# A change to a kernel

A Trainium2 kernel in Tile for eight cores. Each change is traced through the code before it is run; then its result is given, and at the end why.

## The inputs

From the reference program:

~~~python
kernel_name = 'mk_seq_postln_d1_jaxref_r8_41ce86'
_drawn_inputs = setup_float32
def setup_float32(seed: int=0):
    np.random.seed(seed)
    _w = jnp.asarray
    def _L0_attn_setup():
        import jax, jax.numpy as jnp
        import numpy as np
        HEADS = 16
        DIM_HEAD = 64
        B, T, C = (4, 256, 128)
        def apply_rope(x):
            d = x.shape[-1]
            seq_len = x.shape[1]
            inv_freq = 1.0 / 10000.0 ** (jnp.arange(0, d, 2, dtype=jnp.float32) / d)
            pos = jnp.arange(seq_len, dtype=jnp.float32)
            ang = pos[:, None] * inv_freq[None, :]
            sin = jnp.sin(ang)[None]
            cos = jnp.cos(ang)[None]
            x1, x2 = (x[..., 0::2], x[..., 1::2])
            rot = jnp.stack([x1 * cos - x2 * sin, x1 * sin + x2 * cos], axis=-1)
            return rot.reshape(x.shape)
        key = jax.random.key(0)
        ks = jax.random.split(key, 6)
        inner = HEADS * DIM_HEAD
        w = 0.02
        return {'x': jax.random.normal(ks[0], (B, T, C), dtype=jnp.float32), 'Wq': jax.random.normal(ks[1], (C, inner), dtype=jnp.float32) * w, 'Wk': jax.random.normal(ks[2], (C, inner), dtype=jnp.float32) * w, 'Wv': jax.random.normal(ks[3], (C, inner), dtype=jnp.float32) * w, 'Wo': jax.random.normal(ks[4], (inner, C), dtype=jnp.float32) * w, 'bo': jnp.zeros((C,), dtype=jnp.float32)}
    _L0_attn_in = _L0_attn_setup()
    def _L0_ffn_setup():
        import jax, jax.numpy as jnp
        import numpy as np
        B, S, H, E, K, I = (4, 256, 128, 8, 2, 512)
        GATE_EPS = 1e-06
        LN_EPS = 1e-05
        key = jax.random.key(0)
        k0, k1, k2, k3 = jax.random.split(key, 4)
        x = jax.random.normal(k0, (B, S, H), jnp.float32)
        gate_w = jax.random.normal(k1, (E, H), jnp.float32) * np.float32(np.sqrt(2.0 / (H + E)))
        expert_bias = jnp.zeros((E,), jnp.float32)
        w_up = jax.random.normal(k2, (E, I, H), jnp.float32) * np.float32(np.sqrt(2.0 / (H + I)))
        w_down = jax.random.normal(k3, (E, H, I), jnp.float32) * np.float32(np.sqrt(2.0 / (H + I)))
        return {'x': x, 'gate_w': gate_w, 'expert_bias': expert_bias, 'w_up': w_up, 'w_down': w_down}
    _L0_ffn_in = _L0_ffn_setup()
    _d = {'L0_attn_x': _L0_attn_in['x'], 'L0_attn_Wq': _L0_attn_in['Wq'], 'L0_attn_Wk': _L0_attn_in['Wk'], 'L0_attn_Wv': _L0_attn_in['Wv'], 'L0_attn_Wo': _L0_attn_in['Wo'], 'L0_attn_bo': _L0_attn_in['bo'], 'L0_ffn_gate_w': _L0_ffn_in['gate_w'], 'L0_ffn_expert_bias': _L0_ffn_in['expert_bias'], 'L0_ffn_w_up': _L0_ffn_in['w_up'], 'L0_ffn_w_down': _L0_ffn_in['w_down']}
    _x0 = _d['L0_attn_x']
    _d['L0_attn_x'] = jax.random.normal(jax.random.fold_in(jax.random.key(0), 1), (8, 512, 128), dtype=_x0.dtype)
    del _x0
    return _d
def setup_float32(seed=0):
    import zlib
    import numpy as np
    out = dict(_drawn_inputs(seed))
    spreads = {'L0_attn_bo': (0.0, 0.1), 'L0_ffn_expert_bias': (0.0, 0.1)}
    factors = {'L0_attn_Wq': 8.0, 'L0_attn_Wk': 8.0}
    for name, (base, spread) in spreads.items():
        noise = np.random.default_rng([zlib.crc32(name.encode()), seed]).standard_normal(out[name].shape)
        drawn = base * np.exp(spread * noise) if base else spread * noise
        out[name] = jnp.asarray(drawn.astype(out[name].dtype))
    for name, factor in factors.items():
        out[name] = (out[name] * factor).astype(out[name].dtype)
    return out
def setup_inputs():
    return {k: jnp.asarray(v).astype(jnp.bfloat16) for k, v in setup_float32(0).items()}
~~~

## The kernel

This version passes the check below.

~~~python
import contextlib
import ml_dtypes
import numpy as np
from concourse import bass, mybir
BF = mybir.dt.bfloat16
F32 = mybir.dt.float32
ACT = mybir.ActivationFunctionType
OP = mybir.AluOpType
ALL = [list(range(8))]
ET = mybir.EngineType
COMPUTE = (ET.PE, ET.Activation, ET.DVE, ET.Pool)
def input_shard_spec():
    s = ("core_a", "core_b", "hbm")
    return {
        "L0_attn_x": (s, None, None),
        "L0_ffn_w_up": (s, None, None),
        "L0_ffn_w_down": (s, None, None),
    }
def kernel(tc, ins, outs):
    nc = tc.nc
    T, C, H, D, E, I = 512, 128, 16, 64, 8, 512
    out = outs[0]
    NWARM = 9
    f = np.arange(32, dtype=np.float64)
    ang = np.arange(T, dtype=np.float64)[None, :] * (1.0 / 10000.0 ** (2 * f / D))[:, None]
    co = np.tile(np.repeat(np.cos(ang), 2, axis=0), (2, 1))
    si = np.tile(np.repeat(np.sin(ang), 2, axis=0) * np.tile([[-1.0], [1.0]], (32, 1)), (2, 1))
    tab = np.concatenate([co, si], axis=1)
    tab_d = nc.inline_tensor(tab.astype(ml_dtypes.bfloat16), name="rope_tab")
    id_d = nc.inline_tensor(np.eye(128, dtype=np.float32), name="ident")
    idb_d = nc.inline_tensor(np.eye(128).astype(ml_dtypes.bfloat16), name="identb")
    with (
        tc.sbuf_pool(name="const", bufs=1) as cp,
        tc.sbuf_pool(name="work", bufs=4) as wp,
        tc.psum_pool(name="ps_w", bufs=4) as psw,
        tc.manual_schedule(engines=set(COMPUTE)),
        contextlib.ExitStack() as tail,
        contextlib.ExitStack() as attn_psum,
    ):
        pss = attn_psum.enter_context(tc.psum_pool(name="ps_s", bufs=2))
        x_t = cp.tile([128, 2, 2, C], BF, name="x_t")
        nc.sync.dma_start(out=x_t[:], in_=ins["L0_attn_x"][0].rearrange("(a p n) d -> p a n d", a=2, n=2))
        idb = cp.tile([128, 128], BF, name="idb")
        nc.scalar.dma_start(out=idb[:], in_=idb_d[:, :])
        wq = cp.tile([128, 1024], BF, name="wq")
        wk = cp.tile([128, 1024], BF, name="wk")
        wv = cp.tile([128, 1024], BF, name="wv")
        cs = cp.tile([128, 2, T], BF, name="cs")
        nc.sync.dma_start(out=wq[:, 0:256], in_=ins["L0_attn_Wq"][:, 0:256])
        nc.scalar.dma_start(out=cs[:], in_=tab_d[:, :].rearrange("p (a t) -> p a t", a=2))
        nc.sync.dma_start(out=wk[:, 0:256], in_=ins["L0_attn_Wk"][:, 0:256])
        nc.sync.dma_start(out=wq[:, 256:1024], in_=ins["L0_attn_Wq"][:, 256:1024])
        nc.sync.dma_start(out=wk[:, 256:1024], in_=ins["L0_attn_Wk"][:, 256:1024])
        nc.sync.dma_start(out=wv[:], in_=ins["L0_attn_Wv"][:, :])
        wu_n = cp.tile([128, 4, 128], BF, name="wu_n")
        nc.sync.dma_start(out=wu_n[:], in_=ins["L0_ffn_w_up"][0].rearrange("(p c) h -> p c h", c=4))
        wd_n = cp.tile([128, 512], BF, name="wd_n")
        nc.sync.dma_start(out=wd_n[:], in_=ins["L0_ffn_w_down"][0])
        wo = cp.tile([128, 8, C], BF, name="wo")
        nc.sync.dma_start(out=wo[:], in_=ins["L0_attn_Wo"][:, :].rearrange("(g p) c -> p g c", p=128))
        gw = cp.tile([8, 128], BF, name="gw")
        nc.sync.dma_start(out=gw[:], in_=ins["L0_ffn_gate_w"][:, :])
        bo = cp.tile([1, C], BF, name="bo")
        nc.sync.dma_start(out=bo[:], in_=ins["L0_attn_bo"][:].unsqueeze(0))
        eb_b = cp.tile([128, E], BF, name="eb_b")
        nc.sync.dma_start(out=eb_b[:], in_=ins["L0_ffn_expert_bias"][:].partition_broadcast(128))
        idf = cp.tile([128, 128], F32, name="idf")
        nc.sync.dma_start(out=idf[:], in_=id_d[:, :])
        nc.scalar.preload_act_table(ACT.Exp)
        warm = cp.tile([128, 512], BF, name="warm")
        nc.vector.memset(warm[:], 0.0)
        vA = cp.tile([128, 4, H, D + 1], BF, name="vA")
        nc.gpsimd.memset(vA[:, :, :, D : D + 1], 1.0)
        one_row = cp.tile([1, 128], BF, name="one_row")
        nc.gpsimd.memset(one_row[:], 1.0)
        mhalf = cp.tile([128, 2], F32, name="mhalf")
        nc.gpsimd.memset(mhalf[:], -0.5)
        wqs = cp.tile([128, 512], BF, name="wqs")
        wks = cp.tile([128, 512], BF, name="wks")
        def swap(copy, w, ws, lo, hi):
            copy(
                ws[:, lo:hi].rearrange("c (f two) -> c f two", two=2),
                w[:, lo:hi].rearrange("c (f two) -> c f two", two=2)[:, :, ::-1],
            )
        swap(nc.scalar.copy, wq, wqs, 0, 256)
        swap(nc.vector.tensor_copy, wk, wks, 0, 256)
        tri = cp.tile([128, 128], BF, name="tri")
        nc.gpsimd.memset(tri[:], 0.0)
        nc.gpsimd.affine_select(
            tri[:], tri[:], pattern=[[1, 128]], compare_op=OP.is_ge, fill=-1e30, base=0, channel_multiplier=-1
        )
        swap(nc.gpsimd.tensor_copy, wk, wks, 256, 512)
        swap(nc.gpsimd.tensor_copy, wq, wqs, 256, 512)
        warm_ps = psw.tile([128, 512], F32, name="w")
        for i in range(NWARM):
            nc.tensor.matmul(warm_ps[:], warm[:, 0:128], warm[:])
        xT = cp.tile([128, T], BF, name="xT")
        for a in range(2):
            xT_ps = psw.tile([128, 2, 128], BF, name="w")
            for n in range(2):
                nc.tensor.transpose(xT_ps[:, n, :], x_t[:, a, n, :], idb[:])
            (nc.scalar.copy if a else nc.vector.tensor_copy)(
                xT[:, a * 256 : a * 256 + 256].rearrange("c (p n) -> c p n", n=2), xT_ps[:].rearrange("c n p -> c p n")
            )
        mine = cp.tile([128, 1024], BF, name="mine")
        every = [cp.tile([128, 8, 256], BF, name=f"every{i}") for i in range(4)]
        def turn_weights():
            wu_ps = psw.tile([128, 1024], BF, name="w")
            for c in range(4):
                nc.tensor.transpose(wu_ps[:, c * 128 : (c + 1) * 128], wu_n[:, c, :], idb[:])
            wdv = wd_n[:].rearrange("h (p c) -> h c p", c=4)
            for c in range(4):
                nc.tensor.transpose(wu_ps[:, 512 + c * 128 : 512 + (c + 1) * 128], wdv[:, c, :], idb[:])
            nc.vector.tensor_copy(mine[:], wu_ps[:])
        def send_weights(i):
            with tc.collective(replica_groups=ALL, shared_outs=[every[i][:]], sems=1) as cc:
                (recv,) = cc.sems
                inc = cc.remote_dma_broadcast_einops(
                    every[i][:], mine[:, i * 256 : i * 256 + 256], remote_sem=recv, repeat="R p f -> S p R f"
                )
                cc.wait_inc(recv, inc, acquire=[every[i][:]])
        gwT = cp.tile([128, 8], F32, name="gwT")
        def small_prep():
            gw_ps = psw.tile([128, 8], BF, name="w")
            nc.tensor.transpose(gw_ps[:], gw[:], idb[:8, :8])
            nc.vector.tensor_copy(gwT[:], gw_ps[:])
        def make_v(c, n):
            v_ps = psw.tile([128, 512], F32, name="w")
            nc.tensor.matmul(v_ps[:], xT[:, c * 128 : (c + 1) * 128], wv[:, n * 512 : (n + 1) * 512])
            yield
            nc.scalar.copy(vA[:, c, n * 8 : n * 8 + 8, 0:D], v_ps[:].rearrange("p (h d) -> p h d", d=D))
        qk = [cp.tile([128, 2, T], BF, name=f"qk{g}") for g in range(8)]
        rot = {(nm, g): qk[g][:, i, :] for i, nm in enumerate("qk") for g in range(8)}
        def make_qk(g, hf, evac, adder):
            ts = slice(hf * 256, hf * 256 + 256)
            ps = psw.tile([128, 2, 256], F32, name="w")
            for i, w in enumerate((wq, wk)):
                nc.tensor.matmul(ps[:, i, :], w[:, g * 128 : (g + 1) * 128], xT[:, ts])
            yield
            r = wp.tile([128, 4, 256], BF, name="r4", bufs=6)
            evac(r[:, 0:2, :], ps[:])
            for i in range(2):
                nc.sync.dma_start(out=r[i:128:2, 2:4, :], in_=r[1 - i : 128 : 2, 0:2, :])
            yield
            m = wp.tile([128, 4, 256], BF, name="m4")
            nc.vector.tensor_mul(
                m[:].rearrange("p (a i) t -> p a i t", i=2),
                r[:].rearrange("p (a i) t -> p a i t", i=2),
                cs[:, :, ts].unsqueeze(2).to_broadcast([128, 2, 2, 256]),
            )
            adder.tensor_add(qk[g][:, :, ts], m[:, 0:2, :], m[:, 2:4, :])
        def make_rot(nm, g, hf, via_act, pool_add):
            w, ws = (wq, wqs) if nm == "q" else (wk, wks)
            ts = slice(hf * 256, hf * 256 + 256)
            ps = psw.tile([128, 2, 256], F32, name="w")
            wg = w[:, g * 128 : (g + 1) * 128]
            nc.tensor.matmul(ps[:, 0, :], wg, xT[:, ts])
            nc.tensor.matmul(ps[:, 1, :], ws[:, g * 128 : (g + 1) * 128], xT[:, ts])
            src = ps
            if via_act:
                yield
                src = wp.tile([128, 2, 256], BF, name="rs")
                nc.scalar.copy(src[:], ps[:])
            yield
            m = wp.tile([128, 2, 256], BF, name="rm")
            nc.vector.tensor_mul(m[:], src[:], cs[:, :, ts])
            (nc.gpsimd if pool_add else nc.vector).tensor_add(rot[nm, g][:, ts], m[:, 0, :], m[:, 1, :])
        PT = {}
        def off(kb, c):
            if c < 2:
                return c * 128 if kb == 0 else 256
            base = {0: 384, 1: 640, 2: 896, 3: 1152}[kb]
            return base + (0 if kb == 3 else (c - 2) * 128)
        regions = [
            (0, 384, [(0, 0, 256), (1, 128, 256)]),
            (384, 512, [(0, 256, 512), (1, 256, 512)]),
            (896, 384, [(2, 256, 512), (3, 384, 512)]),
        ]
        def scores(g, rg, pe_mask=False):
            q, k = rot["q", g], rot["k", g]
            base, width, parts = regions[rg]
            if pe_mask:
                (kb, q0, q1), last = parts
                parts = [(kb, q0, q0 + 128), (kb, q0 + 128, q1), last]
            s_ps = pss.tile([128, 2, 512], F32, name="s")
            if pe_mask:
                for j in range(2):
                    nc.tensor.matmul(
                        s_ps[:, j, 0:512].rearrange("p (b q) -> p b q", q=256)[:, :, 0:128],
                        idb[:],
                        tri[:].unsqueeze(1).to_broadcast([128, 2, 128]),
                        start=True,
                        stop=False,
                    )
            o = 0
            for kb, q0, q1 in parts:
                for j in range(2):
                    r0 = 64 * j
                    nc.tensor.matmul(
                        s_ps[:, j, o : o + q1 - q0],
                        k[r0 : r0 + 64, kb * 128 : (kb + 1) * 128],
                        q[r0 : r0 + 64, q0:q1],
                        start=not pe_mask,
                        stop=not pe_mask or kb == parts[-1][0],
                        tile_position=(r0, 0),
                    )
                o += q1 - q0
            dst = PT[g][:, :, base : base + width]
            nc.scalar.activation(dst, s_ps[:, :, 0:width], ACT.Exp, scale=0.125)
            if rg != 1 and not pe_mask:
                dg = PT[g][:, :, base : base + 384].rearrange("p h (b q) -> p h b q", q=128)[:, :, 0:3:2, :]
                nc.gpsimd.affine_select(
                    dg, dg, pattern=[[0, 2], [0, 2], [1, 128]], compare_op=OP.is_ge, fill=0.0, base=0, channel_multiplier=-1
                )
        OT = cp.tile([128, 8, T], BF, name="OT")
        rz_all = cp.tile([128, 4, H], F32, name="rz_all")
        def attend(g, c, on):
            o_ps = psw.tile([128, 4, 65], F32, name="w")
            for j in range(4):
                for kb in range(c + 1):
                    o = off(kb, c)
                    nc.tensor.matmul(
                        o_ps[:, j, :], PT[2 * g + j // 2][:, j % 2, o : o + 128], vA[:, kb, g * 4 + j, :], start=(kb == 0), stop=(kb == c)
                    )
            yield
            rz = rz_all[:, c, g * 4 : g * 4 + 4].unsqueeze(2)
            nc.vector.reciprocal(rz, o_ps[:, :, 64:65])
            nc.vector.tensor_mul(on[:, c % 2], o_ps[:, :, 0:64], rz.to_broadcast([128, 4, D]))
        def turn_out(g, hf, on):
            t_ps = psw.tile([128, 2, 2, 128], BF, name="w")
            for n in range(2):
                for i in range(2):
                    nc.tensor.transpose(
                        t_ps[:, i, n, :], on[:, n, 2 * i : 2 * i + 2, :].rearrange("p j d -> p (j d)"), idb[:]
                    )
            yield
            nc.vector.tensor_copy(
                OT[:, g * 2 : g * 2 + 2, hf * 256 : hf * 256 + 256], t_ps[:].rearrange("p i n q -> p i (n q)")
            )
        def run(it):
            for _ in it:
                pass
        def layernorm_stats(y, st, mv, rs, ns):
            for n in range(ns):
                nc.vector.bn_stats(st[:, n, :], y[:, n, :])
            yield
            for n in range(ns):
                nc.vector.bn_aggr(mv[:, n, :], st[:, n, :])
            if ns == 1:
                yield
            ve = wp.tile([128, ns], F32, name=f"ve{ns}")
            nc.vector.tensor_scalar(ve[:], mv[:, :, 1], 1e-5, None, op0=OP.add)
            nc.gpsimd.tensor_tensor(rs, ve[:], mhalf[:, 0:ns], OP.pow)
        def exp_by_tanh(ex, dl):
            th = wp.tile([128, 2, E], F32, name="th")
            nc.scalar.activation(th[:], dl[:], ACT.Tanh, scale=0.5)
            yield
            om = wp.tile([128, 2, E], F32, name="om")
            nc.vector.tensor_scalar(om[:], th[:], -1.0, 1.0, op0=OP.mult, op1=OP.add)
            yield
            nc.vector.reciprocal(om[:], om[:])
            yield
            nc.vector.scalar_tensor_tensor(ex[:], th[:], 1.0, om[:], op0=OP.add, op1=OP.mult)
            yield
        x1 = cp.tile([128, 4, C], F32, name="x1")
        x2 = cp.tile([128, 4, C], F32, name="x2")
        x1Tb = cp.tile([128, T], BF, name="x1Tb")
        gate = cp.tile([128, 4, E], F32, name="gate")
        def post_attn(hf, turn_copy=nc.vector.tensor_copy):
            hs = slice(hf * 256, hf * 256 + 256)
            y_ps = psw.tile([128, 2, C], F32, name="w")
            otv = OT[:, :, hs].rearrange("p i (q n) -> p i n q", n=2)
            for n in range(2):
                for i in range(8):
                    nc.tensor.matmul(y_ps[:, n, :], otv[:, i, n, :], wo[:, i, :], start=(i == 0), stop=False)
                nc.tensor.matmul(y_ps[:, n, :], one_row[:], bo[:], start=False, stop=True)
                yield
            y = wp.tile([128, 2, C], F32, name="y")
            nc.vector.tensor_add(y[:], y_ps[:], x_t[:, hf])
            st = wp.tile([128, 2, 6], F32, name="sta")
            mv = wp.tile([128, 2, 2], F32, name="mva")
            rs = wp.tile([128, 2], F32, name="rsa")
            yield from layernorm_stats(y, st, mv, rs[:], 2)
            yield
            for n in range(2):
                nc.vector.tensor_scalar(
                    x1[:, hf * 2 + n, :], y[:, n, :], mv[:, n, 0:1], rs[:, n : n + 1], op0=OP.subtract, op1=OP.mult
                )
            if hf:
                nc.gpsimd.tensor_add(x2[:], x1[:], x1[:])
            yield
            xt_ps = psw.tile([128, 256], F32, name="w")
            for n in range(2):
                nc.tensor.transpose(xt_ps[:, n * 128 : (n + 1) * 128], x1[:, hf * 2 + n, :], idf[:])
            yield
            x1Tf = wp.tile([128, 256], F32, name="x1Tf")
            turn_copy(x1Tb[:, hs], xt_ps[:])
            yield
            nc.vector.tensor_copy(x1Tf[:], xt_ps[:])
            yield
            l_ps = psw.tile([128, 2, E], F32, name="w")
            for n in range(2):
                nc.tensor.matmul(l_ps[:, n, :], x1Tf[:, n * 128 : (n + 1) * 128], gwT[:])
            yield
            L = wp.tile([128, 2, E], F32, name="L")
            nc.vector.tensor_add(L[:], l_ps[:], eb_b[:].unsqueeze(1).to_broadcast([128, 2, E]))
            m8 = wp.tile([128, 2, 8], F32, name="m8")
            for n in range(2):
                nc.vector.max(m8[:, n, :], L[:, n, :])
            dl = wp.tile([128, 2, E], F32, name="dl")
            nc.vector.tensor_sub(dl[:], L[:], m8[:, :, 0:1].to_broadcast([128, 2, E]))
            mk = wp.tile([128, 2, E], F32, name="mk")
            nc.vector.tensor_tensor(mk[:], L[:], m8[:, :, 1:2].to_broadcast([128, 2, E]), OP.is_ge)
            yield
            ex = wp.tile([128, 2, E], F32, name="ex")
            yield from exp_by_tanh(ex, dl)
            em = wp.tile([128, 2, E], F32, name="em")
            nc.vector.tensor_mul(em[:], ex[:], mk[:])
            zs = wp.tile([128, 2, 2], F32, name="zs")
            nc.vector.reduce_sum(zs[:, :, 0:1], ex[:], axis=mybir.AxisListType.X)
            yield
            nc.vector.reduce_sum(zs[:, :, 1:2], em[:], axis=mybir.AxisListType.X)
            yield
            dn = wp.tile([128, 2, 1], F32, name="dn")
            nc.vector.scalar_tensor_tensor(dn[:], zs[:, :, 0:1], 1e-6, zs[:, :, 1:2], op0=OP.mult, op1=OP.add)
            yield
            nc.vector.reciprocal(dn[:], dn[:])
            yield
            nc.vector.tensor_mul(gate[:, hf * 2 : hf * 2 + 2, :], em[:], dn[:].to_broadcast([128, 2, E]))
        acc = cp.tile([128, 4, C], F32, name="acc")
        def ffn_up(sl, e):
            u_ps = psu.tile([128, 4, 128], F32, name="u")
            for ic in range(4):
                nc.tensor.matmul(
                    u_ps[:, ic, :], every[ic // 2][:, e, ic % 2 * 128 : ic % 2 * 128 + 128], x1Tb[:, sl * 128 : (sl + 1) * 128]
                )
            hT = wp.tile([128, 4, 128], BF, name="hT", bufs=6)
            nc.scalar.activation(hT[:], u_ps[:], ACT.Gelu)
            return hT
        def ffn_down(sl, e, hT):
            a = acc[:, sl, :]
            d_ps = psw.tile([128, C], F32, name="w")
            for ic in range(4):
                nc.tensor.matmul(
                    d_ps[:], hT[:, ic, :], every[2 + ic // 2][:, e, ic % 2 * 128 : ic % 2 * 128 + 128], start=(ic == 0), stop=(ic == 3)
                )
            gt = gate[:, sl, e : e + 1]
            if e == 0:
                nc.vector.tensor_scalar(a, d_ps[:], gt, None, op0=OP.mult)
            else:
                nc.vector.scalar_tensor_tensor(a, d_ps[:], gt, a, op0=OP.mult, op1=OP.add)
        ones = cp.tile([128, 1], BF, name="ones")
        nc.gpsimd.memset(ones[:], 1.0)
        flag = cp.tile([1, 1], mybir.dt.int32, name="flag")
        def check_sums():
            lo = cp.tile([128, 64], BF, name="lo")
            rza = rz_all[:].rearrange("p c h -> p (c h)")
            nc.vector.tensor_scalar(lo[:], rza, 1e-20, None, op0=OP.is_ge)
            ok = cp.tile([128, 64], BF, name="ok")
            nc.vector.scalar_tensor_tensor(ok[:], rza, 1e20, lo[:], op0=OP.is_le, op1=OP.mult)
            yield
            n_ps = psw.tile([1, 64], F32, name="w")
            nc.tensor.matmul(n_ps[:], ones[:], ok[:])
            nok = cp.tile([1, 1], F32, name="nok")
            nc.vector.reduce_sum(nok[:], n_ps[:], axis=mybir.AxisListType.X)
            nc.vector.tensor_copy(flag[:], nok[:])
        def exact_attention():
            for g in range(8):
                for c in range(4):
                    n = (c + 1) * 128
                    sf = wp.tile([128, 2, 512], F32, name="fs", bufs=2)
                    for j in range(2):
                        r0 = 64 * j
                        s_ps = psu.tile([128, 512], F32, name="u")
                        nc.tensor.matmul(
                            s_ps[:, 0:n],
                            rot["q", g][r0 : r0 + 64, c * 128 : (c + 1) * 128],
                            rot["k", g][r0 : r0 + 64, 0:n],
                            tile_position=(r0, 0),
                        )
                        nc.scalar.copy(sf[:, j, 0:n], s_ps[:, 0:n])
                    dg = sf[:, :, n - 128 : n]
                    nc.gpsimd.affine_select(
                        dg, dg, pattern=[[0, 2], [-1, 128]], compare_op=OP.is_ge, fill=-3e38, base=0, channel_multiplier=1
                    )
                    mx = wp.tile([128, 2], F32, name="fm")
                    nc.vector.reduce_max(mx[:], sf[:, :, 0:n], axis=mybir.AxisListType.X)
                    nc.gpsimd.tensor_scalar(mx[:], mx[:], -0.125, None, op0=OP.mult)
                    pb = wp.tile([128, 2, 512], BF, name="fp", bufs=2)
                    for j in range(2):
                        nc.scalar.activation(pb[:, j, 0:n], sf[:, j, 0:n], ACT.Exp, scale=0.125, bias=mx[:, j : j + 1])
                    t_ps = psw.tile([128, 4, 2, 128], BF, name="w")
                    for kb in range(c + 1):
                        for j in range(2):
                            nc.tensor.transpose(t_ps[:, kb, j, :], pb[:, j, kb * 128 : (kb + 1) * 128], idb[:])
                    for kb in range(c + 1):
                        o = off(kb, c)
                        nc.scalar.copy(PT[g][:, :, o : o + 128], t_ps[:, kb, :, :])
            for g in range(4):
                for hf in range(2):
                    on = wp.tile([128, 2, 4, D], BF, name="on")
                    for n in range(2):
                        run(attend(g, hf * 2 + n, on))
                    run(turn_out(g, hf, on))
        fin = cp.tile([128, 4, C], BF, name="fin")
        zt = cp.tile([128, 4, C], F32, name="zt")
        sts = cp.tile([128, 2, 4, 6], F32, name="sts")
        mvs = cp.tile([128, 2, 4, 2], F32, name="mvs")
        rss = cp.tile([128, 2, 4], F32, name="rss")
        def final(n, pool_z, pool_fin):
            sl = slice(n, n + 1)
            yield from layernorm_stats(acc[:, sl, :], sts[:, 0, sl], mvs[:, 0, sl], rss[:, 0, sl], 1)
            if pool_z:
                nc.gpsimd.tensor_mul(zt[:, n, :], acc[:, n, :], rss[:, 0, sl].to_broadcast([128, C]))
                nc.gpsimd.tensor_add(zt[:, n, :], zt[:, n, :], x2[:, n, :])
            else:
                yield
                nc.vector.scalar_tensor_tensor(
                    zt[:, n, :], acc[:, n, :], rss[:, 0, sl], x2[:, n, :], op0=OP.mult, op1=OP.add
                )
            yield
            yield from layernorm_stats(zt[:, sl, :], sts[:, 1, sl], mvs[:, 1, sl], rss[:, 1, sl], 1)
            if not pool_fin:
                yield
            (nc.gpsimd if pool_fin else nc.vector).tensor_scalar(
                fin[:, n, :], zt[:, n, :], mvs[:, 1, n, 0:1], rss[:, 1, sl], op0=OP.subtract, op1=OP.mult
            )
        sw = cp.tile([128, 6], F32, name="sw")
        mvw = cp.tile([128, 2], F32, name="mvw")
        def last_stats():
            nc.vector.bn_stats(sw[:], x2[:, 3, :])
            yield
            nc.vector.bn_aggr(mvw[:], sw[:])
            yield
            nc.vector.tensor_scalar(mvw[:, 1:2], mvw[:, 1:2], 1e-5, None, op0=OP.add)
        def final_last():
            a, w, z = acc[:, 3, :], x2[:, 3, :], zt[:, 3, :]
            ma, va, r, r2 = mvs[:, 0, 3, 0:1], mvs[:, 0, 3, 1:2], rss[:, 0, 3:4], rss[:, 1, 3:4]
            yield from layernorm_stats(acc[:, 3:4, :], sts[:, 0, 3:4], mvs[:, 0, 3:4], r, 1)
            yield
            cov2 = wp.tile([128, 2], F32, name="cov2")
            nc.vector.scalar_tensor_tensor(z, a, ma, w, op0=OP.subtract, op1=OP.mult, accum_out=cov2[:, 0:1])
            nc.vector.tensor_scalar(cov2[:, 1:2], cov2[:, 0:1], 2.0 / C, None, op0=OP.mult)
            yield
            vz = wp.tile([128, 2], F32, name="vz")
            nc.vector.tensor_scalar(vz[:, 0:1], va, r, cov2[:, 1:2], op0=OP.mult, op1=OP.add)
            nc.vector.tensor_scalar(vz[:, 1:2], vz[:, 0:1], r, mvw[:, 1:2], op0=OP.mult, op1=OP.add)
            nc.gpsimd.tensor_tensor(r2, vz[:, 1:2], mhalf[:, 0:1], OP.pow)
            mz = wp.tile([128, 1], F32, name="mz")
            nc.vector.tensor_scalar(mz[:], ma, r, mvw[:, 0:1], op0=OP.mult, op1=OP.add)
            nc.vector.scalar_tensor_tensor(z, a, r, w, op0=OP.mult, op1=OP.add)
            yield
            nc.vector.tensor_scalar(fin[:, 3, :], z, mz[:], r2, op0=OP.subtract, op1=OP.mult)
        gath = cp.tile([128, 8, 4 * C], BF, name="gath")
        def send(cc, i, s0, s1):
            dst = gath[:, :, s0 * C : s1 * C]
            inc = cc.remote_dma_broadcast_einops(
                dst, fin[:, s0:s1, :].rearrange("p c d -> p (c d)"), remote_sem=cc.sems[i], repeat="R p f -> S p R f"
            )
            cc.wait_inc(cc.sems[i], inc, acquire=[dst])
        def store(hf):
            nc.sync.dma_start(
                out=out[:, hf * 256 : hf * 256 + 256, :].rearrange("b (p n) d -> p b (n d)", n=2),
                in_=gath[:, :, hf * 2 * C : (hf + 1) * 2 * C],
            )
        for g in range(8):
            PT[g] = cp.tile([128, 2, 1280], BF, name=f"PT{g}")
        UNITS = [(g, 0) for g in range(8)] + [(g, 1) for g in range(8)]
        def rope(t, nm):
            g, hf = UNITS[t]
            return make_rot(nm, g, hf, nm == "k" and t < 2, t > 0)
        ons = {}
        def pv(t):
            q, n = divmod(t, 2)
            if n == 0:
                ons[q] = wp.tile([128, 2, 4, D], BF, name="on")
            return attend(q % 4, (q // 4) * 2 + n, ons[q])
        def tout(q):
            return turn_out(q % 4, q // 4, ons.pop(q))
        def gstep(it, n=1):
            for _ in range(n):
                next(it, None)
        rq, rk = rope(0, "q"), rope(0, "k")
        for it in (rk, rq, rk, rq, rk):
            gstep(it)
        run(rq)
        run(rk)
        rq, rk = rope(1, "q"), rope(1, "k")
        for it in (rk, rq, rk):
            gstep(it)
        run(rq)
        run(rk)
        vs = {0: (0, 0), 1: (1, 0), 3: (0, 1), 4: (1, 1), 5: (2, 0), 6: (3, 0), 8: (2, 1), 9: (3, 1)}
        pa0, pa1 = post_attn(0), post_attn(1)
        def qkmaker(u):
            g, hf = UNITS[u]
            return make_qk(g, hf, nc.scalar.copy if u < 12 else nc.vector.tensor_copy, nc.gpsimd if u < 12 else nc.vector)
        making = {}
        make_at = {0: [4], 1: [5], 2: [6], 3: [7], 4: [8, 9], 5: [10], 6: [11], 7: [12], 8: [13], 9: [14], 10: [15]}
        prev_pv = iter(())
        for t in range(16):
            g, hf = UNITS[t]
            run(prev_pv)
            scores(g, hf, not hf and g % 2 == 0)
            new = make_at.get(t, ())
            for u in new:
                making[u] = qkmaker(u)
                gstep(making[u])
            if hf:
                scores(g, 2, g == 7)
            for u in new:
                gstep(making[u])
            if t + 2 < 4:
                rq, rk = rope(t + 2, "q"), rope(t + 2, "k")
                for it in (rq, rk):
                    gstep(it)
                run(rq)
                run(rk)
            elif t + 2 < 16:
                run(making.pop(t + 2))
            if t >= 2:
                prev_pv = pv(t - 2)
                gstep(prev_pv)
            gstep(pa0, {11: 1, 12: 3, 13: 1, 14: 1, 15: 2}.get(t, 0))
            if t >= 4 and t % 2 == 0:
                run(tout((t - 4) // 2))
            if t in vs:
                run(make_v(*vs[t]))
            if t == 2:
                turn_weights()
            if t == 7:
                small_prep()
            if t in (5, 7, 9, 11):
                send_weights((t - 5) // 2)
        attn_psum.close()
        psu = tail.enter_context(tc.psum_pool(name="ps_u", bufs=4, reuse_waits="tile"))
        f0, f1, f2, f3 = final(0, True, True), final(1, True, True), final(2, False, False), final_last()
        ls = last_stats()
        chk = check_sums()
        p14, p15, t6 = pv(14), pv(15), tout(6)
        units = [(n, e) for n in range(4) for e in range(8)]
        hs = []
        def up(i):
            hs.append(ffn_up(*units[i]))
        up(0)
        run(prev_pv)
        gstep(p14)
        run(p14)
        up(1)
        gstep(pa0)
        gstep(t6)
        gstep(pa0)
        run(t6)
        gstep(p15)
        gstep(pa0)
        run(p15)
        up(2)
        up(3)
        gstep(pa0, 2)
        t7 = tout(7)
        gstep(t7)
        run(t7)
        run(pa0)
        plan = {
            4: [pa1, chk], 5: [pa1, pa1], 6: [pa1, chk], 8: [pa1], 10: [pa1], 11: [pa1, f0], 12: [pa1, f0], 13: [f0], 14: [pa1],
            15: [pa1], 16: [pa1], 17: [pa1, pa1, f0], 18: [pa1, pa1, pa1, f0],
            19: [f1, f0], 20: [f1], 21: [f1], 22: [ls], 23: [ls], 24: [ls], 25: [f1], 26: [f1], 27: [f2, f1], 28: [f2],
            29: [f2], 31: [f2],
        }
        for i in range(3, 32):
            if i > 3:
                up(i)
            if i == 19:
                run(pa1)
                cc = tail.enter_context(
                    tc.collective(replica_groups=ALL, shared_outs=[gath[:]], sems=2)
                )
            if i == 9:
                n_ok = nc.values_load(flag[:], engines=COMPUTE, min_val=0, max_val=8192)
            ffn_down(*units[i - 3], hs[i - 3])
            for it in plan.get(i, ()):
                gstep(it)
        for i in range(29, 32):
            ffn_down(*units[i], hs[i])
            gstep(f2)
        run(f2)
        send(cc, 0, 0, 3)
        store(0)
        run(f3)
        send(cc, 1, 3, 4)
        store(1)
~~~

## The check

Each version is built for the chip and then run in the instruction-level simulator with its race detector on. The run must end, and the outputs must be finite and agree with the reference within bounds. A version can fail by a data race, a semaphore race, a deadlock, NaN or inf, wrong values, a read of memory that it has not written, or a refusal by the build. The simulator fills memory that was never written with NaN and refuses most reads of bytes that still belong to an earlier tile. Tile gives a tile its slot at its first write; tiles of one tag take their slots in the order in which the code first writes them, while other ready work may be reordered; a deadlock over slots is found when the kernel is built. The race detector takes semaphore waits and drains, with what follows from them, as order. Queue order serves between TensorE's matmuls and transposes, except in the row-tile case below; on another engine it does not order a compute instruction's write after an earlier compute instruction's read, whatever the distance. It also counts as data races, when nothing orders them, two engines on one PSUM bank and 32-partition quadrant, reads included; two matmuls from different row tiles of one tiling mode into one bank and quadrant; and two Pool instructions in which different Q7 cores both read or both write the same 16 partitions, the cores being counted from each operand's start partition. A wait on an engine's compute instruction covers its earlier compute instructions. Most reads of SBUF or PSUM bytes last written under another tensor's name are refused, padding included.

## Change 1, to the kernel above

~~~diff
--- before.py
+++ after.py
@@ -296,7 +296,7 @@
             x1Tf = wp.tile([128, 256], F32, name="x1Tf")
             turn_copy(x1Tb[:, hs], xt_ps[:])
             yield
-            nc.vector.tensor_copy(x1Tf[:], xt_ps[:])
+            nc.scalar.copy(x1Tf[:], xt_ps[:])
             yield
             l_ps = psw.tile([128, 2, E], F32, name="w")
             for n in range(2):
@@ -420,8 +420,7 @@
                 )
             yield
             yield from layernorm_stats(zt[:, sl, :], sts[:, 1, sl], mvs[:, 1, sl], rss[:, 1, sl], 1)
-            if not pool_fin:
-                yield
+            yield
             (nc.gpsimd if pool_fin else nc.vector).tensor_scalar(
                 fin[:, n, :], zt[:, n, :], mvs[:, 1, n, 0:1], rss[:, 1, sl], op0=OP.subtract, op1=OP.mult
             )
@@ -562,11 +561,11 @@
         run(t7)
         run(pa0)
         plan = {
-            4: [pa1, chk], 5: [pa1, pa1], 6: [pa1, chk], 8: [pa1], 10: [pa1], 11: [pa1, f0], 12: [pa1, f0], 13: [f0], 14: [pa1],
-            15: [pa1], 16: [pa1], 17: [pa1, pa1, f0], 18: [pa1, pa1, pa1, f0],
-            19: [f1, f0], 20: [f1], 21: [f1], 22: [ls], 23: [ls], 24: [ls], 25: [f1], 26: [f1], 27: [f2, f1], 28: [f2],
-            29: [f2], 31: [f2],
+            4: [pa1, chk], 5: [pa1, pa1], 6: [pa1, chk], 8: [pa1], 10: [pa1], 11: [pa1, f0], 12: [pa1, f0], 13: [f0, ls],
+            14: [pa1, ls], 15: [pa1, ls], 16: [pa1, f0], 17: [pa1, f0, pa1], 18: [pa1, f0, pa1, pa1], 19: [f1, f0], 20: [f1],
+            21: [f1], 24: [f1], 25: [f1], 26: [f1], 27: [f2, f1], 28: [f2], 29: [f2], 31: [f2],
         }
+        downs = {19: [], 24: [20, 21]}
         for i in range(3, 32):
             if i > 3:
                 up(i)
@@ -575,14 +574,27 @@
                 cc = tail.enter_context(
                     tc.collective(replica_groups=ALL, shared_outs=[gath[:]], sems=2)
                 )
-            if i == 9:
+            for u in downs.get(i, [i - 4 if 19 < i < 24 else i - 3]):
+                ffn_down(*units[u], hs[u])
+            if i == 14:
                 n_ok = nc.values_load(flag[:], engines=COMPUTE, min_val=0, max_val=8192)
-            ffn_down(*units[i - 3], hs[i - 3])
             for it in plan.get(i, ()):
                 gstep(it)
         for i in range(29, 32):
             ffn_down(*units[i], hs[i])
             gstep(f2)
+        gstep(f3)
+        with tc.If(n_ok < 8192, preferred_fallthrough_block=False):
+            exact_attention()
+            for hf in range(2):
+                run(post_attn(hf, nc.scalar.copy))
+            for u in units:
+                ffn_down(*u, ffn_up(*u))
+            run(final(0, True, True))
+            run(final(1, True, True))
+            gstep(final(2, False, False), 7)
+            run(last_stats())
+            gstep(final_last(), 1)
         run(f2)
         send(cc, 0, 0, 3)
         store(0)
~~~

### Trace

1. The hunks in order.
 - `post_attn`: the second evacuation of `xt_ps` (pool `ps_w`, tag "w") into `x1Tf` moves from VectorE to ScalarE.
 - `final`: the yield before the `fin` write becomes unconditional.
 - `plan`: `ls` moves to 13–15, `f0` gains a step at 16, and `f1` gains one at 24. The new dict `downs` shifts `ffn_down` for i = 19..24.
 - Loop: the down call is driven by `downs`, and `values_load(flag)` moves from i = 9 to 14, after the down.
 - Tail: `gstep(f3)`, then a `tc.If(n_ok < 8192)` that calls `exact_attention`, `post_attn`, the FFN, `final`, `last_stats` and one step of `final_last`. New tags are "fs", "fm" and "fp".

2. ScalarE copy of `xt_ps`. The operand is fp32 PSUM and the output fp32 SBUF; the Trainium skill's PSUM page lets ScalarE read PSUM. `turn_copy(x1Tb[:, hs], xt_ps[:])` is still VectorE on the fast path. Can the two reads meet in one bank? That page counts reads against reads as a collision, so order is required. Both go through the one tile `xt_ps`, and Tile orders any two engines on the same bank within a tensor; ScalarE therefore waits for the VectorE copy. A later tile in that slot waits for the release, which depends on both readers. Next, `nc.tensor.matmul(l_ps..., x1Tf...)` waits on ScalarE as the tracked writer. Closed by the tracked dependency, not by queue order.

3. Can that ScalarE copy sit in a cycle? For `pa0`, steps 7 and 8 both come at t = 15 (1+3+1+1+2 = 8). ScalarE's earlier work there is exps and copies, whose PE producers are emitted earlier. For `pa1`, `xt_ps` is written at i = 10, read at 11 and at 12; only two `d_ps` tiles of tag "w" come between, against 4 slots. `l_ps` is written at 14 and read at 15, with one `d_ps` between. No tile needs a slot whose last reader is emitted later.

4. `final` counts. With `pool_z` and `pool_fin` true, the segments are: bn_stats; bn_aggr; ve, pow and the Pool mul/add; bn_stats of zt; bn_aggr; ve and pow; `fin`. That is seven. `f0` runs at 11, 12, 13, 16, 17, 18, 19: seven, so `fin[:,0]` is written. `f1` runs at 19, 20, 21, 24, 25, 26, 27: seven, so `fin[:,1]` is written. `f2` (both flags false) has seven yields and eight segments, the last being `fin`. It runs at 27, 28, 29, 31 and three times in the tail loop: seven, stopping just before `fin`. `run(f2)` after the If writes it.

5. Downs. For i = 3..18, u = 0..15. i = 19 gives none; i = 20..23 give 16..19; i = 24 gives 20 and 21; i = 25..31 give 22..28; the tail gives 29..31. Each unit occurs once and in order, and e == 0 starts each `acc` slice.
 - `acc[:,0]` is complete at i = 10 (u = 7) and `f0` starts at 11.
 - `acc[:,1]` is complete at 18 and `f1` starts at 19.
 - `acc[:,2]` is complete at 26 (u = 23) and `f2` starts at 27.
 - `acc[:,3]` is complete after the tail loop, and `gstep(f3)` follows.

6. `hT` has 6 slots. `up(i)` takes the slot of unit i−6. At i = 24 that is unit 18, consumed at i = 22; at i = 23 it is 17, consumed at 21; at i = 25 it is 19, consumed at 23. At most five are live during the shift, so no slot cycle forms. "u" tiles are read at once by Gelu.

7. `gate` and `x2`. Counting `pa1`: 4→1, 5→2 and 3, 6→4, 8→5, 10→6, 11→7, 12→8, 14→9, 15→10, 16→11, 17→12 and 13, 18→14–16, and `run(pa1)` at 19 finishes. `x2` is written in segment 5, at i = 8. `ls` reads `x2[:,3]` at 13 and finishes its three segments by 15; `f0` reads `x2[:,0]` at 13. `gate[:,2]` is first read by u = 16 at i = 20, after i = 19. `x1Tb`'s second half is written at 11 and `up(16)` reads it at 16. All are written first.

8. `values_load`. `chk` runs at 4 and 6; the second run writes `flag` by `tensor_copy(flag[:], nok[:])`. The load at 14 follows. `n_ps` sums 128 ones over 64 columns: 8192 when every reciprocal lies in [1e-20, 1e20]. Scores have a deviation near 1.81²·8·0.125 ≈ 3.3, so row sums stay far inside those bounds, and `n_ok < 8192` should be false.

9. The If body must still build. Engines used inside are PE, ScalarE, VectorE and Pool, which match `engines=COMPUTE`; no line inside issues a DMA. GpSimd operands there are `sf`, `mx` and other SBUF tiles, never PSUM. `s_ps` alternates "u" tiles, one per row tile r0 = 0 and 64, each in its own bank. `t_ps` is [128,4,2,128] bf16 = 2048 bytes, one bank. `sf` and `pb` are written over 0:n and read over 0:n. `off(kb, c)` stays below 1280.

10. Space: "fs" 2·4096, "fp" 2·2048 and "fm" are new, about 12.3 KiB. Constants come to about 130 KiB (PT 40, every 16, qk 16, gath 8, OT 8, vA 8 and the rest) and work about 47 KiB, so the total nears 190 KiB against about 208. It fits. PSUM has 4 "w" plus 4 "u" banks, since `attn_psum.close()` freed the scores.

11. Is state consistent on both sides of the branch? The body leaves `f2`'s state at seven segments by `gstep(final(2, False, False), 7)`, and `f3`'s at one by `gstep(final_last(), 1)`. These match steps 4 and 5. `ve1` and similar tiles are written and consumed within a segment, so no work slot is held open across the If. Every `d_ps` and `hT` has been read by then.

12. The If stands inside the open `tc.collective` context entered at i = 19. `fin` is read only by `send` afterwards, and `gath` is not touched inside. SP is outside the load's engine set; how the builder carries semaphores over a block it skips is not in the printed lines. Nothing printed contradicts it.

13. Weighing. The slot, step and ordering counts all close. The riskiest new access is the ScalarE read of `xt_ps` beside the VectorE read of the same bank, closed by Tile's same-bank ordering within a tensor. What remains is the build of the branch within the collective. The forecast is a pass.

Verdict before the run: it passes the check (chance of passing: 80 in 100).

### Result

The version passed the check.

## Why change 1 passed

A near version read memory that it had not written, or went out of bounds:

~~~text
concourse.bass_interp.WorkerFailure: Worker process crashed during simulation: 2 (exit code 1), 6 (exit code 1)
Worker 2 raised RuntimeError: Attempt to read data for sbuf tensor fin_199 (id: 50) accessed memory that's partially uninitialized
(The other workers' errors are in this exception's `raised`, and on stderr.)
~~~

From that version to this one:

~~~diff
--- before.py
+++ after.py
@@ -562,9 +562,9 @@
         run(pa0)
         plan = {
-            4: [pa1, chk], 5: [pa1, pa1], 6: [pa1, chk], 8: [pa1], 10: [pa1], 11: [pa1, f0], 12: [pa1, f0], 13: [f0], 14: [pa1],
-            15: [pa1], 16: [pa1], 17: [pa1, pa1, f0], 18: [pa1, pa1, pa1, f0],
-            19: [f1, f0], 20: [f1], 21: [f1], 22: [ls], 23: [ls], 24: [ls], 25: [f1], 26: [f1], 27: [f2, f1], 28: [f2],
-            29: [f2], 30: [f1], 31: [f2],
+            4: [pa1, chk], 5: [pa1, pa1], 6: [pa1, chk], 8: [pa1], 10: [pa1], 11: [pa1, f0], 12: [pa1, f0], 13: [f0, ls],
+            14: [pa1, ls], 15: [pa1, ls], 16: [pa1, f0], 17: [pa1, f0, pa1], 18: [pa1, f0, pa1, pa1], 19: [f1, f0], 20: [f1],
+            21: [f1], 24: [f1], 25: [f1], 26: [f1], 27: [f2, f1], 28: [f2], 29: [f2], 31: [f2],
         }
+        downs = {19: [], 24: [20, 21]}
         for i in range(3, 32):
             if i > 3:
@@ -575,5 +575,6 @@
                     tc.collective(replica_groups=ALL, shared_outs=[gath[:]], sems=2)
                 )
-            ffn_down(*units[i - 3], hs[i - 3])
+            for u in downs.get(i, [i - 4 if 19 < i < 24 else i - 3]):
+                ffn_down(*units[u], hs[u])
             if i == 14:
                 n_ok = nc.values_load(flag[:], engines=COMPUTE, min_val=0, max_val=8192)
~~~

Tile emits only what the Python generators are stepped through, so a generator stopped early leaves its last write out of the program. That is where this change could most easily have broken. The unconditional `yield` in `final` puts the Pool `fin` write into a seventh segment: bn_stats, bn_aggr, pow with the z update, bn_stats, bn_aggr, pow, `fin`.

In the near version's plan `f0` stands at 11, 12, 13, 17, 18 and 19, six steps, and nothing runs it to the end. `fin[:, 0, :]` is then written only by `run(final(0, True, True))` inside `tc.If(n_ok < 8192, ...)`, an arm skipped for these inputs. `send(cc, 0, 0, 3)` reads `fin[:, 0:3, :]`, and the message reports `fin_199` as "partially uninitialized". It does not print the slice; slot 0 is likely, since `f1` has seven steps there (19, 20, 21, 25, 26, 27, 30) and `run(f2)` finishes slot 2.

The passing plan adds `16: [pa1, f0]`, giving `f0` seven steps, and keeps seven for `f1`. The deciding rule, no read of unwritten memory, comes from the check and the message; the counts come from the code.

On a chip. No chip run of this version is shown, and a pass in the simulator leaves that open.

The trace in hindsight. Step 4 decided it: "`f0` runs at 11, 12, 13, 16, 17, 18, 19: seven" recounts correctly, as do seven for `f1` and seven plus `run(f2)` for `f2`. Step 5's order of downs and step 6's peak of five live `hT` tiles against six slots also recount correctly.

Step 12 rested on builder handling that is not printed; the pass settles that the branch builds inside the open collective and that the skipped path runs. Execution of the arm itself, including `exact_attention`, was not run if the flag is 8192, as step 8's estimate makes likely. Step 13 ranked the `xt_ps` reads highest, while the near failure lay in step 4's count.

To carry over. When a change adds a `yield` to a hand-stepped generator, recount every schedule entry for each instance and check that its final write is emitted on the path taken before the send reads that slice.
